# A change to a kernel

A Trainium2 kernel in raw Bass. Each change is traced through the code before it is run; then its result is given, and at the end why.

## The inputs

From the reference program:

~~~python
kernel_name = 'mk_conv_preact_d1_conv_nchw128_r4_0f927a'
~~~

The reference program's inputs, by name, type and shape:

~~~text
x: float32 [2, 32, 64, 64]
L0_conv_e0b0c1: float32 [32, 32, 3, 3]
L0_conv_e0b0c2: float32 [32, 32, 3, 3]
L0_conv_e0b1c1: float32 [32, 32, 3, 3]
L0_conv_e0b1c2: float32 [32, 32, 3, 3]
L0_conv_e1b0c1: float32 [32, 32, 3, 3]
L0_conv_e1b0c2: float32 [32, 32, 3, 3]
L0_conv_e1b0ds: float32 [32, 32, 1, 1]
L0_conv_e1b1c1: float32 [32, 32, 3, 3]
L0_conv_e1b1c2: float32 [32, 32, 3, 3]
L0_conv_e2b0c1: float32 [32, 32, 3, 3]
L0_conv_e2b0c2: float32 [32, 32, 3, 3]
L0_conv_e2b0ds: float32 [32, 32, 1, 1]
L0_conv_e2b1c1: float32 [32, 32, 3, 3]
L0_conv_e2b1c2: float32 [32, 32, 3, 3]
L0_conv_dec0w: float32 [32, 32, 2, 2]
L0_conv_dec1w: float32 [32, 32, 2, 2]
~~~

## The kernel

This version passes the check below.

~~~python
from contextlib import ExitStack
import concourse.bass as bass
from concourse import mybir
F32 = mybir.dt.float32
F32R = mybir.dt.float32r
BF16 = mybir.dt.bfloat16
ACT = mybir.ActivationFunctionType
ALU = mybir.AluOpType
IMAGES, CH, SIDE = 2, 32, 64
P = 4 * CH
BLOCKS = [SIDE // 2, SIDE // 4, SIDE // 8]
FRONT = [2, 2, 1]
EVEN_ROWS = [f + b + 1 for f, b in zip(FRONT, BLOCKS)]
EVEN_COLS = [38, 22, 12]
ODD_ROWS = [b + 1 for b in BLOCKS]
ODD_COLS = [b + 2 for b in BLOCKS]
BN_SCALE = float(1.0 / (1.0 + 0.001) ** 0.5)
GN_EPS = 1e-5
BANK = 512
BANKS = 8
STATS = 6
STATS_ROWS = [(0, 10), (10, 12), (22, 10)]
VALUES = STATS * len(STATS_ROWS)
NORM_ROWS = [(0, 12), (12, 20)]
LEAD = 1
FILL = 2
WARM_UP = [18, 11]
RAW_SLOTS = 4
RELU_SLOTS = 4
WEIGHTS = [
    ("e0b0c1", 4, BN_SCALE), ("e0b0c2", 4, BN_SCALE), ("e0b1c1", 4, BN_SCALE), ("e0b1c2", 4, BN_SCALE),
    ("e1b0c1", 9, BN_SCALE), ("e1b0c2", 4, BN_SCALE), ("e1b0ds", 1, BN_SCALE),
    ("e1b1c1", 4, BN_SCALE), ("e1b1c2", 4, BN_SCALE),
    ("e2b0c1", 9, BN_SCALE), ("e2b0c2", 4, BN_SCALE), ("e2b0ds", 1, BN_SCALE),
    ("e2b1c1", 4, BN_SCALE), ("e2b1c2", 4, BN_SCALE),
    ("dec0w", 4, BN_SCALE), ("dec1w", 4, BN_SCALE ** 3),
]
W_INDEX = {name: k for k, (name, _, _) in enumerate(WEIGHTS)}
class Stage:
    def __init__(self, name, kind, level, rows, residual=None, shortcut=None):
        self.name, self.kind, self.level, self.rows = name, kind, level, rows
        self.residual, self.shortcut = residual, shortcut
        self.together = level == 2 or kind in ("dec0", "dec1")
        self.direct = level > 0
        if kind in ("dec0", "dec1"):
            self.total = 2 if kind == "dec0" else 8
            return
        self.total = ODD_ROWS[level] if kind in ("odd", "down") else BLOCKS[level]
STAGES = [
    Stage("e0b0c1", "odd", 0, 11),
    Stage("e0b0c2", "even", 0, 16, residual="normed"),
    Stage("e0b1c1", "odd", 0, 11),
    Stage("e0b1c2", "even", 0, 16, residual="block0"),
    Stage("e1b0c1", "down", 1, 17),
    Stage("e1b0c2", "even", 1, 16, shortcut="e1b0ds"),
    Stage("e1b1c1", "odd", 1, 17),
    Stage("e1b1c2", "even", 1, 16, shortcut="identity"),
    Stage("e2b0c1", "down", 2, 9),
    Stage("e2b0c2", "even", 2, 8, shortcut="e2b0ds"),
    Stage("e2b1c1", "odd", 2, 9),
    Stage("e2b1c2", "even", 2, 8, shortcut="identity"),
    Stage("dec0w", "dec0", 1, 1),
    Stage("dec1w", "dec1", 0, 1),
]
class Piece:
    def __init__(self, stage, index, images, row, rows):
        self.stage, self.index, self.images, self.row, self.rows = stage, index, images, row, rows
def cut_pieces():
    pieces = []
    for s, stage in enumerate(STAGES):
        for images in [range(IMAGES)] if stage.together else [range(i, i + 1) for i in range(IMAGES)]:
            for row in range(0, stage.total, stage.rows):
                pieces.append(Piece(s, len(pieces), images, row, min(stage.rows, stage.total - row)))
    return pieces
PIECES = cut_pieces()
def last_piece(stage, images, last_row):
    return max(p.index for p in PIECES if p.stage == stage and p.images[0] <= images[-1]
               and images[0] <= p.images[-1] and p.row <= last_row)
def last_row_read(piece):
    stage = STAGES[piece.stage]
    end = piece.row + piece.rows - 1
    if stage.kind == "odd":
        return min(end, BLOCKS[stage.level] - 1)
    if stage.kind == "down":
        return min(2 * end, BLOCKS[stage.level - 1] - 1)
    if stage.kind == "even":
        return end + 1
    return BLOCKS[2] - 1 if stage.kind == "dec0" else piece.row // 4
def build(nc, x, consts, weights, out):
    ctx = ExitStack()
    with ctx:
        def sb(name, shape, dt=F32):
            return ctx.enter_context(nc.sbuf_tensor(name, shape, dt))
        def sem(name):
            return ctx.enter_context(nc.semaphore(name))
        x_sb = sb("x_sb", [P, IMAGES, 32, 32])
        normed = sb("normed", [P, IMAGES, 32, 32])
        block0 = sb("block0", [P, IMAGES, 32, 32])
        skip0 = sb("skip0", [P, 8, IMAGES, 2, 8, 8])
        skip1 = sb("skip1", [P, 2, IMAGES, 2, 8, 8])
        result = sb("result", [P, 8, IMAGES * 2 * 64])
        even = [sb(f"even{v}", [P, 2, IMAGES, EVEN_ROWS[v], EVEN_COLS[v]], F32R) for v in range(3)]
        odd = [sb(f"odd{v}", [P, 2, IMAGES, ODD_ROWS[v], ODD_COLS[v]], F32R) for v in range(3)]
        up = sb("up", [P, 2, 2, IMAGES * 2 * 64], F32R)
        corner = [sb(f"corner{v}", [P, 2, IMAGES, BLOCKS[v], BLOCKS[v]], F32R) for v in (1, 2)]
        inside = [sb(f"inside{v}", [P, IMAGES if v == 2 else 1, ODD_ROWS[v], ODD_COLS[v]]) for v in range(3)]
        zeros = sb("zeros", [P, BANK], BF16)
        relu = sb("relu", [P, RELU_SLOTS, BANK])
        raw = sb("raw", [P, RAW_SLOTS, 9, P])
        w_sb = [sb(f"w_{n}", [P, 2, m, P], F32R) for n, m, _ in WEIGHTS]
        same_channel = sb("same_channel", [P, P + 4])
        quad_mask = same_channel[:, P:P + 4]
        eye = sb("eye", [P, P])
        eye_r = sb("eye_r", [P, P], F32R)
        stats = sb("stats", [P, IMAGES, VALUES])
        spread = sb("spread", [P, IMAGES, 4, VALUES])
        moments = sb("moments", [P, IMAGES, 2])
        eps4 = sb("eps4", [P, 2])
        scratch = sb("scratch", [P, IMAGES, 8])
        psum = ctx.enter_context(nc.psum_tensor("psum", [P, BANKS, BANK], F32))
        const_loaded = sem("const_loaded")
        eye_loaded = sem("eye_loaded")
        x_loaded = [[sem(f"x_loaded{i}_{h}") for h in range(len(STATS_ROWS))] for i in range(IMAGES)]
        w_loaded = [sem(f"w_loaded_{n}") for n, _, _ in WEIGHTS]
        zeros_set = sem("zeros_set")
        eye_ready = sem("eye_ready")
        ground_set = sem("ground_set")
        norm_step = sem("norm_step")
        stats_spread = sem("stats_spread")
        stats_summed = sem("stats_summed")
        moments_ready = sem("moments_ready")
        deviation = sem("deviation")
        scale_ready = sem("scale_ready")
        norm_ready = sem("norm_ready")
        norm_hi_first = sem("norm_hi_first")
        norm_hi = sem("norm_hi")
        norm_lo_first = sem("norm_lo_first")
        norm_lo = sem("norm_lo")
        w_hi = sem("w_hi")
        w_scaled = sem("w_scaled")
        w_lo_first = sem("w_lo_first")
        w_lo = sem("w_lo")
        summed = sem("summed")
        relu_ready = sem("relu_ready")
        hi_ready = sem("hi_ready")
        lo_ready = sem("lo_ready")
        lo_kept = sem("lo_kept")
        hi_direct = sem("hi_direct")
        lo_direct = sem("lo_direct")
        up_lo_second = sem("up_lo_second")
        corner_ready = sem("corner_ready")
        skip1_ready = sem("skip1_ready")
        skip0_scaled = sem("skip0_scaled")
        skip0_added = sem("skip0_added")
        skip0_ready = sem("skip0_ready")
        result_ready = sem("result_ready")
        stored = sem("stored")
        def wait_w_lo(engine, k):
            if k == 0:
                engine.wait_ge(w_lo_first, 2)
            else:
                engine.wait_ge(w_lo, k)
        def even_inside(level, half, images, row, rows):
            f, b = FRONT[level], BLOCKS[level]
            at = even[level][:, half, images[0]:images[-1] + 1, f + row:f + row + rows, f:f + b]
            return at if len(images) > 1 else at[:, 0]
        def made_by(piece, half):
            stage = STAGES[piece.stage]
            if piece is DEC0[1] and half:
                return up_lo_second
            if stage.direct:
                return lo_direct if half else hi_direct
            if half == 0:
                return hi_ready
            return lo_ready if stage.residual is None else lo_kept
        def wait_half(engine, index, half):
            signal = made_by(PIECES[index], half)
            engine.wait_ge(signal, sum(made_by(p, half) is signal for p in PIECES[:index + 1]))
        def bank_of(piece):
            return psum[:, piece.index % BANKS, :]
        def blocks_in(flat, piece):
            stage = STAGES[piece.stage]
            cols = ODD_COLS[stage.level] if stage.kind in ("odd", "down") else BLOCKS[stage.level]
            count = len(piece.images)
            if count == 1:
                return flat[:, 0:piece.rows * cols].rearrange("p (r c) -> p r c", c=cols)
            return flat[:, 0:count * piece.rows * cols].rearrange("p (i r c) -> p i r c", i=count, c=cols)
        def fp32_of(piece):
            if STAGES[piece.stage].kind == "dec0":
                return relu[:, piece.index % RELU_SLOTS, 0:256]
            if STAGES[piece.stage].residual is not None:
                return block0[:, piece.images[0], piece.row:piece.row + piece.rows, :]
            return blocks_in(relu[:, piece.index % RELU_SLOTS, :], piece)
        def split_of(piece, half):
            stage = STAGES[piece.stage]
            if stage.kind == "dec0":
                return up[:, half, piece.row]
            if stage.kind in ("odd", "down"):
                at = odd[stage.level][:, half, piece.images[0]:piece.images[-1] + 1,
                                      piece.row:piece.row + piece.rows, :]
                return at if len(piece.images) > 1 else at[:, 0]
            return even_inside(stage.level, half, piece.images, piece.row, piece.rows)
        def up_lo(engine, piece, signal):
            engine.wait_ge(relu_ready, piece.index + 1)
            wait_half(engine, piece.index, 0)
            engine.tensor_tensor(split_of(piece, 1), fp32_of(piece), split_of(piece, 0).bitcast(F32),
                                 ALU.subtract).then_inc(signal, 1)
        LEVEL0 = [p for p in PIECES if STAGES[p.stage].level == 0 and STAGES[p.stage].kind != "dec1"]
        LAST = [p for p in PIECES if STAGES[p.stage].kind == "dec1"]
        DEC0 = [p for p in PIECES if STAGES[p.stage].kind == "dec0"]
        last_of = {stage.name: last_piece(s, range(IMAGES), stage.total - 1) for s, stage in enumerate(STAGES)}
        scaled = result[:].rearrange("p n c -> p (n c)")[:, 0:4 * P].rearrange("p (m c) -> p m c", m=4)
        block = ctx.enter_context(nc.Block())
        @block.sync
        def _(sp):
            def load_x(image):
                for n, (row, rows) in enumerate(STATS_ROWS):
                    sp.dma_start(x_sb[:, image, row:row + rows, :],
                                 x[:, image, row:row + rows, :]).then_inc(x_loaded[image][n], 16)
            load_x(0)
            sp.dma_start(same_channel[:], consts[:, 0:P + 4]).then_inc(const_loaded, 16)
            for k, (name, products, _) in enumerate(WEIGHTS):
                if k >= RAW_SLOTS:
                    wait_w_lo(sp, k - RAW_SLOTS)
                sp.dma_start(raw[:, k % RAW_SLOTS, 0:products, :], weights[k][:]).then_inc(w_loaded[k], 16)
                if k == 0:
                    load_x(1)
                if k == 1:
                    sp.dma_start(eye[:], consts[:, P + 4:]).then_inc(eye_loaded, 16)
            stores = [(0, 1), (1, 1), (2, 2), (4, 2), (6, 2)]
            for first, count in stores:
                sp.wait_ge(result_ready, first + count)
                sp.dma_start(out[:, first:first + count], result[:, first:first + count]).then_inc(stored, 16)
            sp.wait_ge(stored, 16 * len(stores))
        @block.gpsimd
        def _(pool):
            for v in range(3):
                f, b = FRONT[v], BLOCKS[v]
                maps = even[v][:].bitcast(F32).rearrange("p h i r c -> p (h i) r c")
                pool.memset(maps[:, :, 0:f, :], 0.0)
                pool.memset(maps[:, :, f + b:, :], 0.0)
                pool.memset(maps[:, :, f:f + b, 0:f], 0.0)
                pool.memset(maps[:, :, f:f + b, f + b:], 0.0).then_inc(zeros_set, 1)
            pool.wait_ge(w_hi, 1)
            pool.wait_ge(w_scaled, 1)
            for half in range(2):
                at = slice(2 * half, 2 * half + 2)
                pool.tensor_tensor(w_sb[0][:, 1, at], scaled[:, at], w_sb[0][:, 0, at].bitcast(F32),
                                   ALU.subtract).then_inc(w_lo_first, 1)
            for image in range(IMAGES):
                row, rows = NORM_ROWS[1]
                pool.wait_ge(norm_ready, (image + 1) * len(NORM_ROWS))
                pool.wait_ge(norm_hi, image + 1)
                pool.tensor_tensor(even_inside(0, 1, [image], row, rows), normed[:, image, row:row + rows, :],
                                   even_inside(0, 0, [image], row, rows).bitcast(F32),
                                   ALU.subtract).then_inc(norm_lo, 1)
            for piece in LEVEL0:
                if STAGES[piece.stage].residual is None:
                    wait_half(pool, piece.index, 0)
                    pool.tensor_tensor(split_of(piece, 1), fp32_of(piece), split_of(piece, 0).bitcast(F32),
                                       ALU.subtract).then_inc(lo_ready, 1)
            for image in range(IMAGES):
                pool.wait_ge(skip0_scaled, image + 1)
                pool.tensor_tensor(normed[:, image], normed[:, image], x_sb[:, image], ALU.add).then_inc(skip0_added, 1)
            wait_half(pool, last_of["e1b1c2"], 1)
            for q in range(4):
                i, j = q // 2, q % 2
                hi, lo = [even_inside(1, half, range(IMAGES), 0, BLOCKS[1])[:, :, i::2, j::2].bitcast(F32)
                          for half in range(2)]
                last = pool.tensor_tensor(skip1[:, i, :, j], hi, lo, ALU.add)
            last.then_inc(skip1_ready, 1)
            up_lo(pool, DEC0[1], up_lo_second)
        @block.scalar
        def _(act):
            def weights_hi(k):
                _, products, scale = WEIGHTS[k]
                act.wait_ge(w_loaded[k], 16)
                act.activation(w_sb[k][:, 0], raw[:, k % RAW_SLOTS, 0:products, :], ACT.Copy,
                               scale=scale).then_inc(w_hi, 1)
            def gather_corners(level, images):
                f, b = FRONT[level - 1], BLOCKS[level - 1]
                for q in range(4):
                    i, j = q // 2, q % 2
                    source = even[level - 1][0:CH, :, images[0]:images[-1] + 1, f + i:f + b:2, f + j:f + b:2]
                    target = corner[level - 1][CH * q:CH * q + CH, :, images[0]:images[-1] + 1]
                    if len(images) > 1:
                        source, target = [t.rearrange("p h i r c -> p (h i) r c") for t in (source, target)]
                    else:
                        source, target = source[:, :, 0], target[:, :, 0]
                    last = act.activation(target, source.bitcast(F32), ACT.Copy)
                last.then_inc(corner_ready, 1)
            act.wait_ge(ground_set, 1)
            act.activation(scratch[:, 0, 7:8], eps4[:, 0:1], ACT.Sqrt)
            weights_hi(0)
            for image in range(IMAGES):
                act.wait_ge(moments_ready, image + 1)
                act.activation(scratch[:, image, 0:1], moments[:, image, 1:2], ACT.Sqrt,
                               bias=eps4[:, 0:1], scale=4.0).then_inc(deviation, 1)
                if image == 0:
                    act.activation(scaled, raw[:, 0, 0:4, :], ACT.Copy, scale=BN_SCALE).then_inc(w_scaled, 1)
                act.wait_ge(scale_ready, image + 1)
                if image == 0:
                    act.wait_ge(zeros_set, 3)
                row, rows = NORM_ROWS[1]
                act.activation(even_inside(0, 0, [image], row, rows), x_sb[:, image, row:row + rows, :],
                               ACT.Identity, bias=scratch[:, image, 6:7],
                               scale=scratch[:, image, 5:6]).then_inc(norm_hi, 1)
            act.wait_ge(eye_loaded, 16)
            act.activation(eye_r[:], eye[:], ACT.Copy).then_inc(eye_ready, 1)
            for piece in LEVEL0:
                act.wait_ge(relu_ready, piece.index + 1)
                act.activation(split_of(piece, 0), fp32_of(piece), ACT.Relu).then_inc(hi_ready, 1)
                if piece.index + 1 < len(WEIGHTS):
                    weights_hi(piece.index + 1)
            for image in range(IMAGES):
                wait_half(act, last_of["e0b1c2"], 1)
                gather_corners(1, [image])
            for image in range(IMAGES):
                act.activation(normed[:, image], block0[:, image], ACT.Relu, scale=BN_SCALE).then_inc(skip0_scaled, 1)
            wait_half(act, last_of["e1b1c2"], 1)
            gather_corners(2, range(IMAGES))
            for image in range(IMAGES):
                act.wait_ge(skip0_added, image + 1)
                for q in range(4):
                    for i in range(2):
                        row = 2 * i + q // 2
                        source = normed[:, image, row::4, q % 2::2].rearrange("p a (b j) -> p a j b", j=2)
                        target = skip0[:, 4 * i + q, image].rearrange("p j a b -> p a j b")
                        last = act.activation(target, source, ACT.Copy)
                last.then_inc(skip0_ready, 1)
        @block.vector
        def _(dve):
            steps = [0]
            def step(instruction):
                steps[0] += 1
                instruction.then_inc(norm_step, 1)
                dve.wait_ge(norm_step, steps[0])
            def weights_lo(k):
                _, products, scale = WEIGHTS[k]
                dve.wait_ge(w_hi, k + 1)
                dve.scalar_tensor_tensor(out=w_sb[k][:, 1], in0=raw[:, k % RAW_SLOTS, 0:products, :], scalar=scale,
                                         in1=w_sb[k][:, 0].bitcast(F32), op0=ALU.mult,
                                         op1=ALU.subtract).then_inc(w_lo, 1)
            def norm(image):
                for n, (row, rows) in enumerate(STATS_ROWS):
                    dve.wait_ge(x_loaded[image][n], 16)
                    last = dve.bn_stats(stats[:, image, STATS * n:STATS * (n + 1)], x_sb[:, image, row:row + rows, :])
                step(last)
                if image == 0:
                    dve.wait_ge(const_loaded, 16)
                dve.tensor_tensor(spread[:, image], stats[:, image].unsqueeze(1).to_broadcast([P, 4, VALUES]),
                                  quad_mask.unsqueeze(2).to_broadcast([P, 4, VALUES]),
                                  ALU.mult).then_inc(stats_spread, 1)
                dve.wait_ge(stats_summed, image + 1)
                dve.bn_aggr(moments[:, image], psum[:, BANKS - 1, 0:4 * VALUES]).then_inc(moments_ready, 1)
                mean, s = moments[:, image, 0:1], scratch[:, image]
                dve.wait_ge(moments_ready, image + 1)
                step(dve.tensor_scalar(s[:, 1:2], moments[:, image, 1:2], 4.0, 4.0 * GN_EPS, ALU.mult, ALU.add))
                step(dve.reciprocal(s[:, 3:4], s[:, 1:2]))
                dve.wait_ge(deviation, image + 1)
                step(dve.reciprocal(s[:, 2:3], s[:, 0:1]))
                step(dve.scalar_tensor_tensor(out=s[:, 5:6], in0=s[:, 3:4], scalar=s[:, 0:1], in1=s[:, 2:3],
                                              op0=ALU.mult, op1=ALU.add))
                if image == 0:
                    dve.wait_ge(zeros_set, 1)
                row, rows = NORM_ROWS[0]
                dve.tensor_scalar(even_inside(0, 0, [image], row, rows), x_sb[:, image, row:row + rows, :], mean,
                                  s[:, 5:6], ALU.subtract, ALU.mult).then_inc(norm_hi_first, 1)
                dve.tensor_scalar(s[:, 6:7], s[:, 5:6], mean, -1.0, ALU.mult, ALU.mult).then_inc(scale_ready, 1)
                for n, (row, rows) in enumerate(NORM_ROWS):
                    dve.tensor_scalar(normed[:, image, row:row + rows, :], x_sb[:, image, row:row + rows, :], mean,
                                      s[:, 5:6], ALU.subtract, ALU.mult).then_inc(norm_ready, 1)
                    if n == 0:
                        dve.wait_ge(norm_hi_first, image + 1)
                        dve.wait_ge(norm_ready, image * len(NORM_ROWS) + 1)
                        dve.tensor_tensor(even_inside(0, 1, [image], row, rows), normed[:, image, row:row + rows, :],
                                          even_inside(0, 0, [image], row, rows).bitcast(F32),
                                          ALU.subtract).then_inc(norm_lo_first, 1)
            dve.memset(zeros[:], 0.0)
            dve.memset(eps4[:], 4.0 * GN_EPS).then_inc(ground_set, 1)
            def masks(levels):
                for v in levels:
                    last = dve.memset(inside[v][:], 1.0)
                step(last)
                for v in levels:
                    b = BLOCKS[v]
                    for m in range(IMAGES if v == 2 else 1):
                        mask = inside[v][:, m]
                        dve.memset(mask[0:64, 0, 0:b + 1], 0.0)
                        dve.memset(mask[64:128, b, 0:b + 1], 0.0)
                        dve.memset(mask[:, :, b + 1:], 0.0)
                        for i in range(2):
                            dve.memset(mask[64 * i:64 * i + 32, 1 - i:b + 1 - i, 0:1], 0.0)
                            last = dve.memset(mask[64 * i + 32:64 * i + 64, 1 - i:b + 1 - i, b:b + 1], 0.0)
                step(last)
            masks([0])
            norm(0)
            norm(1)
            masks([1, 2])
            for piece in PIECES[:DEC0[0].index]:
                stage = STAGES[piece.stage]
                image, rows = piece.images[0], slice(piece.row, piece.row + piece.rows)
                dve.wait_ge(summed, piece.index + 1)
                sums = blocks_in(bank_of(piece), piece)
                if stage.residual is None and piece.index >= RELU_SLOTS:
                    before = PIECES[piece.index - RELU_SLOTS]
                    wait_half(dve, before.index, 1)
                if stage.kind in ("odd", "down"):
                    mask = inside[stage.level][:] if len(piece.images) > 1 else inside[stage.level][:, 0, rows, :]
                for target, signal in ([(split_of(piece, 0), hi_direct)] if stage.direct else []) + \
                        [(fp32_of(piece), relu_ready)]:
                    if stage.kind in ("odd", "down"):
                        last = dve.scalar_tensor_tensor(out=target, in0=sums, scalar=0.0, in1=mask,
                                                        op0=ALU.max, op1=ALU.mult)
                    elif stage.residual == "normed":
                        last = dve.tensor_tensor(target, normed[:, image, rows, :], sums, ALU.add)
                    elif stage.residual == "block0":
                        last = dve.scalar_tensor_tensor(out=target, in0=block0[:, image, rows, :], scalar=0.0,
                                                        in1=sums, op0=ALU.max, op1=ALU.add)
                    else:
                        last = dve.tensor_scalar(target, sums, 0.0, None, ALU.max)
                    last.then_inc(signal, 1)
                if 0 < piece.index < len(WEIGHTS):
                    weights_lo(piece.index)
                if stage.direct:
                    wait_half(dve, piece.index, 0)
                    dve.wait_ge(relu_ready, piece.index + 1)
                    dve.tensor_tensor(split_of(piece, 1), fp32_of(piece), split_of(piece, 0).bitcast(F32),
                                      ALU.subtract).then_inc(lo_direct, 1)
                elif stage.residual is not None:
                    wait_half(dve, piece.index, 0)
                    dve.scalar_tensor_tensor(out=split_of(piece, 1), in0=fp32_of(piece), scalar=0.0,
                                             in1=split_of(piece, 0).bitcast(F32), op0=ALU.max,
                                             op1=ALU.subtract).then_inc(lo_kept, 1)
            dve.wait_ge(skip1_ready, 1)
            for piece in DEC0:
                dve.wait_ge(summed, piece.index + 1)
                wait_half(dve, piece.index - RELU_SLOTS, 1)
                for target, signal in [(split_of(piece, 0), hi_direct), (fp32_of(piece), relu_ready)]:
                    dve.scalar_tensor_tensor(out=target, in0=bank_of(piece)[:, 0:256], scalar=0.0,
                                             in1=skip1[:, piece.row].rearrange("p i j a b -> p (i j a b)"),
                                             op0=ALU.max, op1=ALU.add).then_inc(signal, 1)
                if piece.row == 0:
                    up_lo(dve, piece, lo_direct)
            dve.wait_ge(skip0_ready, IMAGES)
            for piece in LAST:
                dve.wait_ge(summed, piece.index + 1)
                dve.scalar_tensor_tensor(out=result[:, piece.row], in0=bank_of(piece)[:, 0:256], scalar=0.0,
                                         in1=skip0[:, piece.row].rearrange("p i j a b -> p (i j a b)"),
                                         op0=ALU.max, op1=ALU.add).then_inc(result_ready, 1)
        @block.tensor
        def _(pe):
            def products(target, terms, first=True, final=True):
                for n, (w, moving) in enumerate(terms):
                    last = pe.matmul(target, w, moving, start=(first and n == 0),
                                     stop=(final and n == len(terms) - 1))
                return last
            def wait_source(piece, half):
                last = last_row_read(piece)
                if piece.stage == 0:
                    second = last >= NORM_ROWS[1][0]
                    pe.wait_ge(norm_lo_first if half else norm_hi_first, piece.images[0] + 1)
                    if second:
                        pe.wait_ge(norm_lo if half else norm_hi, piece.images[0] + 1)
                else:
                    wait_half(pe, last_piece(piece.stage - 1, piece.images, last), half)
            def sum_stats(image):
                pe.wait_ge(stats_spread, image + 1)
                pe.matmul(psum[:, BANKS - 1, 0:4 * VALUES], same_channel[:, 0:P],
                          spread[:, image].rearrange("p q s -> p (q s)"),
                          start=True, stop=True).then_inc(stats_summed, 1)
            def warm_up(count, bank=BANKS - 2):
                for _ in range(count):
                    pe.matmul(psum[:, bank, 0:256], zeros[:, 0:P], zeros[:, 0:256], start=True, stop=True)
            pe.wait_ge(ground_set, 1)
            warm_up(WARM_UP[0])
            pe.wait_ge(const_loaded, 16)
            sum_stats(0)
            warm_up(WARM_UP[1])
            pe.wait_ge(zeros_set, 3)
            for piece in PIECES[:DEC0[0].index]:
                stage = STAGES[piece.stage]
                k = W_INDEX[stage.name]
                w = w_sb[k]
                images, level = piece.images, stage.level
                at = slice(images[0], images[-1] + 1)
                if piece.index >= BANKS:
                    pe.wait_ge(relu_ready, piece.index - BANKS + 1)
                target = blocks_in(bank_of(piece), piece)
                terms = []
                if stage.shortcut == "identity":
                    if piece.row == 0 and level == 1:
                        pe.wait_ge(eye_ready, 1)
                    terms = [(eye_r[:], even_inside(level, half, images, piece.row, piece.rows)) for half in range(2)]
                elif stage.shortcut is not None:
                    wait_w_lo(pe, W_INDEX[stage.shortcut])
                    pe.wait_ge(corner_ready, images[0] + 1 if level == 1 else IMAGES + 1)
                    ds = w_sb[W_INDEX[stage.shortcut]]
                    hi, lo = [corner[level - 1][:, half, at] for half in range(2)]
                    if len(images) == 1:
                        hi, lo = hi[:, 0], lo[:, 0]
                    terms = [(ds[:, 0, 0], hi), (ds[:, 1, 0], hi), (ds[:, 0, 0], lo)]
                started = len(terms) > 0
                if started:
                    products(target, terms, final=False)
                if stage.kind == "even":
                    source, origin, stride, shifts, cols = odd[level], 0, 1, 2, BLOCKS[level]
                elif stage.kind == "odd":
                    source, origin, stride, shifts, cols = even[level], FRONT[level] - 1, 1, 2, ODD_COLS[level]
                else:
                    source, origin, stride, shifts, cols = even[level - 1], FRONT[level - 1] - 2, 2, 3, ODD_COLS[level]
                def moving(half, s):
                    r = origin + stride * piece.row + s // shifts
                    c = origin + s % shifts
                    blocks = source[:, half, at, r:r + stride * (piece.rows - 1) + 1:stride,
                                    c:c + stride * (cols - 1) + 1:stride]
                    return blocks if len(images) > 1 else blocks[:, 0]
                pe.wait_ge(w_hi, k + 1)
                if level == 2:
                    pe.wait_ge(relu_ready, piece.index + 2 - BANKS)
                    warm_up(FILL, (piece.index + 1) % BANKS)
                wait_source(piece, 0)
                products(target, [(w[:, 0, s], moving(0, s)) for s in range(shifts ** 2)],
                         first=not started, final=False)
                if piece.index == 0:
                    pe.wait_ge(w_lo_first, 1)
                    products(target, [(w[:, 1, s], moving(0, s)) for s in range(2)], first=False, final=False)
                    pe.wait_ge(w_lo_first, 2)
                    products(target, [(w[:, 1, s], moving(0, s)) for s in range(2, 4)], first=False, final=False)
                else:
                    wait_w_lo(pe, k)
                    products(target, [(w[:, 1, s], moving(0, s)) for s in range(shifts ** 2)],
                             first=False, final=False)
                if piece.index == 1:
                    sum_stats(1)
                wait_source(piece, 1)
                products(target, [(w[:, 0, s], moving(1, s)) for s in range(shifts ** 2)],
                         first=False).then_inc(summed, 1)
            w = w_sb[W_INDEX["dec0w"]]
            hi, lo = [even_inside(2, half, range(IMAGES), 0, BLOCKS[2]) for half in range(2)]
            groups = [(piece, j) for piece in DEC0 for j in range(2)]
            def dec0_target(piece, j):
                return bank_of(piece)[:, 0:256].rearrange("p (i j a b) -> p i j a b", i=IMAGES, j=2, a=8)[:, :, j]
            wait_w_lo(pe, W_INDEX["dec0w"])
            pe.wait_ge(relu_ready, DEC0[0].index + 1 - BANKS)
            warm_up(FILL, DEC0[0].index % BANKS)
            wait_source(DEC0[0], 0)
            for n in range(len(groups) + LEAD):
                if n < len(groups):
                    piece, j = groups[n]
                    q = 2 * piece.row + j
                    if j == 0:
                        pe.wait_ge(relu_ready, piece.index - BANKS + 1)
                    pe.matmul(dec0_target(piece, j), w[:, 0, q], hi, start=(j == 0), stop=False,
                              skip_group_check=True)
                    pe.matmul(dec0_target(piece, j), w[:, 1, q], hi, start=False, stop=False,
                              skip_group_check=True)
                if n >= LEAD:
                    piece, j = groups[n - LEAD]
                    if n == LEAD:
                        wait_source(piece, 1)
                    last = pe.matmul(dec0_target(piece, j), w[:, 0, 2 * piece.row + j], lo, start=False, stop=(j == 1),
                                     skip_group_check=True)
                    if j == 1:
                        last.then_inc(summed, 1)
            w = w_sb[W_INDEX["dec1w"]]
            wait_w_lo(pe, W_INDEX["dec1w"])
            pe.wait_ge(relu_ready, LAST[0].index + 1 - BANKS)
            warm_up(FILL, LAST[0].index % BANKS)
            for n in range(len(LAST) + LEAD):
                if n < len(LAST):
                    piece = LAST[n]
                    pe.wait_ge(relu_ready, piece.index - BANKS + 1)
                    wait_source(piece, 0)
                    hi = up[:, 0, piece.row // 4]
                    products(bank_of(piece)[:, 0:256], [(w[:, part, piece.row % 4], hi) for part in range(2)],
                             final=False)
                if n >= LEAD:
                    piece = LAST[n - LEAD]
                    wait_source(piece, 1)
                    products(bank_of(piece)[:, 0:256], [(w[:, 0, piece.row % 4], up[:, 1, piece.row // 4])],
                             first=False).then_inc(summed, 1)
def blocks_of(image_map):
    n, c, h, w = image_map.shape
    return image_map.reshape(n, c, h // 2, 2, w // 2, 2).transpose(3, 5, 1, 0, 2, 4).reshape(4 * c, n, h // 2, w // 2)
def conv_blocks(w, stride):
    import numpy as np
    shifts = stride + 1
    packed = np.zeros((2, 2, w.shape[1], shifts, shifts, 2, 2, w.shape[0]), w.dtype)
    for i, s, o in np.ndindex(2, shifts, 2):
        dy = 2 * s + i - stride * o - (stride - 1)
        for j, t, p in np.ndindex(2, shifts, 2):
            dx = 2 * t + j - stride * p - (stride - 1)
            if 0 <= dy < 3 and 0 <= dx < 3:
                packed[i, j, :, s, t, o, p, :] = w[:, :, dy, dx].T
    return packed.reshape(4 * w.shape[1], shifts * shifts, 4 * w.shape[0])
def shortcut_blocks(w):
    import numpy as np
    packed = np.zeros((4, w.shape[1], 1, 4, w.shape[0]), w.dtype)
    for q in range(4):
        packed[q, :, 0, q, :] = w[:, :, 0, 0].T
    return packed.reshape(4 * w.shape[1], 1, 4 * w.shape[0])
def deconv_blocks(w):
    import numpy as np
    packed = np.zeros((4, w.shape[0], 4, 4 * w.shape[1]), w.dtype)
    for q in range(4):
        packed[q, :, q, :] = w.transpose(0, 2, 3, 1).reshape(w.shape[0], -1)
    return packed.reshape(4 * w.shape[0], 4, 4 * w.shape[1])
def kernel(**inputs):
    import numpy as np
    import concourse.bacc as bacc
    from concourse.bass_utils import run_bass_kernel_spmd
    arrays = {"x_in": np.ascontiguousarray(blocks_of(np.asarray(inputs["x"])))}
    part = np.arange(P)
    consts = np.zeros((P, 2 * P + 4), np.float32)
    consts[:, 0:P] = part[:, None] % CH == part[None, :] % CH
    consts[:, P:P + 4] = part[:, None] // CH == np.arange(4)[None, :]
    consts[:, P + 4:] = part[:, None] == part[None, :]
    arrays["consts_in"] = consts
    for name, _, _ in WEIGHTS:
        w = np.asarray(inputs["L0_conv_" + name])
        if name.startswith("dec"):
            packed = deconv_blocks(w)
        elif name.endswith("ds"):
            packed = shortcut_blocks(w)
        else:
            packed = conv_blocks(w, 2 if name in ("e1b0c1", "e2b0c1") else 1)
        arrays[name + "_in"] = np.ascontiguousarray(packed)
    nc = bacc.Bacc("TRN2", target_bir_lowering=False, num_devices=1)
    ap = {n: nc.dram_tensor(n, a.shape, F32, kind="ExternalInput").ap() for n, a in arrays.items()}
    out = nc.dram_tensor("out", (P, 8, IMAGES * 2 * 64), F32, kind="ExternalOutput").ap()
    build(nc, ap["x_in"], ap["consts_in"], [ap[n + "_in"] for n, _, _ in WEIGHTS], out)
    got = run_bass_kernel_spmd(nc, [arrays], core_ids=[0]).results[0]["out"]
    got = got.reshape(2, 2, CH, 2, 2, 2, IMAGES, 2, 8, 8)
    return np.ascontiguousarray(got.transpose(6, 2, 8, 3, 4, 0, 9, 7, 5, 1).reshape(IMAGES, CH, SIDE, SIDE))
~~~

## The check

Each version is built for the chip and then run in the instruction-level simulator with its race detector on. The run must end, and the outputs must be finite and agree with the reference within bounds. A version can fail by a data race, a semaphore race, a deadlock, NaN or inf, wrong values, a read of memory that it has not written, or a refusal by the build. The simulator fills memory that was never written with NaN and refuses most reads of bytes that still belong to an earlier tile. The race detector takes semaphore waits and drains, with what follows from them, as order. Queue order serves between TensorE's matmuls and transposes, except in the row-tile case below; on another engine it does not order a compute instruction's write after an earlier compute instruction's read, whatever the distance. It also counts as data races, when nothing orders them, two engines on one PSUM bank and 32-partition quadrant, reads included; two matmuls from different row tiles of one tiling mode into one bank and quadrant; and two Pool instructions in which different Q7 cores both read or both write the same 16 partitions, the cores being counted from each operand's start partition. A wait on an engine's compute instruction covers its earlier compute instructions. Most reads of SBUF or PSUM bytes last written under another tensor's name are refused, padding included.

## Change 1, to the kernel above

~~~diff
--- before.py
+++ after.py
@@ -29,13 +29,20 @@
 RELU_SLOTS = 4
 WEIGHTS = [
     ("e0b0c1", 4, BN_SCALE), ("e0b0c2", 4, BN_SCALE), ("e0b1c1", 4, BN_SCALE), ("e0b1c2", 4, BN_SCALE),
-    ("e1b0c1", 9, BN_SCALE), ("e1b0c2", 4, BN_SCALE), ("e1b0ds", 1, BN_SCALE),
+    ("e1b0c1", 7, BN_SCALE), ("e1b0c2", 4, BN_SCALE), ("e1b0ds", 1, BN_SCALE),
     ("e1b1c1", 4, BN_SCALE), ("e1b1c2", 4, BN_SCALE),
     ("e2b0c1", 9, BN_SCALE), ("e2b0c2", 4, BN_SCALE), ("e2b0ds", 1, BN_SCALE),
     ("e2b1c1", 4, BN_SCALE), ("e2b1c2", 4, BN_SCALE),
     ("dec0w", 4, BN_SCALE), ("dec1w", 4, BN_SCALE ** 3),
 ]
+STAGE_NAMES = [w[0] for w in WEIGHTS if not w[0].endswith("ds")]
+STAGE = {name: s for s, name in enumerate(STAGE_NAMES)}
 W_INDEX = {name: k for k, (name, _, _) in enumerate(WEIGHTS)}
+WHOLE = [(1, 1), (1, 2), (2, 1), (2, 2), (0, 0)]
+SIDES = [(0, 0, 2 * CH, 2 * CH, (0, 1)), (0, 2 * CH, 2 * CH, 2 * CH, (0, 2)),
+         (1, 0, CH, CH, (1, 0)), (1, CH, 3 * CH, CH, (1, 0)),
+         (1, 2 * CH, CH, CH, (2, 0)), (1, 3 * CH, 3 * CH, CH, (2, 0))]
+SIDES_BY_ACT = SIDES[:4]
 class Stage:
     def __init__(self, name, kind, level, rows, residual=None, shortcut=None):
         self.name, self.kind, self.level, self.rows = name, kind, level, rows
@@ -62,6 +69,7 @@
     Stage("dec0w", "dec0", 1, 1),
     Stage("dec1w", "dec1", 0, 1),
 ]
+RELU_WIDTH = STAGES[0].rows * ODD_COLS[0]
 class Piece:
     def __init__(self, stage, index, images, row, rows):
         self.stage, self.index, self.images, self.row, self.rows = stage, index, images, row, rows
@@ -101,19 +109,18 @@
         result = sb("result", [P, 8, IMAGES * 2 * 64])
         even = [sb(f"even{v}", [P, 2, IMAGES, EVEN_ROWS[v], EVEN_COLS[v]], F32R) for v in range(3)]
         odd = [sb(f"odd{v}", [P, 2, IMAGES, ODD_ROWS[v], ODD_COLS[v]], F32R) for v in range(3)]
-        up = sb("up", [P, 2, 2, IMAGES * 2 * 64], F32R)
         corner = [sb(f"corner{v}", [P, 2, IMAGES, BLOCKS[v], BLOCKS[v]], F32R) for v in (1, 2)]
+        sides = sb("sides", [P, 2, 2, IMAGES, ODD_ROWS[1], ODD_COLS[1]], F32R)
+        up = corner[0][:].rearrange("p h i r c -> p h (i r c)").rearrange("p h (q n) -> p h q n", q=2)
         inside = [sb(f"inside{v}", [P, IMAGES if v == 2 else 1, ODD_ROWS[v], ODD_COLS[v]]) for v in range(3)]
-        zeros = sb("zeros", [P, BANK], BF16)
-        relu = sb("relu", [P, RELU_SLOTS, BANK])
+        zeros = sb("zeros", [P, BANK // 2], BF16)
+        relu = sb("relu", [P, RELU_SLOTS, RELU_WIDTH])
         raw = sb("raw", [P, RAW_SLOTS, 9, P])
         w_sb = [sb(f"w_{n}", [P, 2, m, P], F32R) for n, m, _ in WEIGHTS]
         same_channel = sb("same_channel", [P, P + 4])
         quad_mask = same_channel[:, P:P + 4]
-        eye = sb("eye", [P, P])
         eye_r = sb("eye_r", [P, P], F32R)
         stats = sb("stats", [P, IMAGES, VALUES])
-        spread = sb("spread", [P, IMAGES, 4, VALUES])
         moments = sb("moments", [P, IMAGES, 2])
         eps4 = sb("eps4", [P, 2])
         scratch = sb("scratch", [P, IMAGES, 8])
@@ -148,6 +155,8 @@
         hi_direct = sem("hi_direct")
         lo_direct = sem("lo_direct")
         up_lo_second = sem("up_lo_second")
+        sides_by_act = sem("sides_by_act")
+        sides_by_dve = sem("sides_by_dve")
         corner_ready = sem("corner_ready")
         skip1_ready = sem("skip1_ready")
         skip0_scaled = sem("skip0_scaled")
@@ -205,11 +214,20 @@
             wait_half(engine, piece.index, 0)
             engine.tensor_tensor(split_of(piece, 1), fp32_of(piece), split_of(piece, 0).bitcast(F32),
                                  ALU.subtract).then_inc(signal, 1)
+        def side_copy(image, copy):
+            side, to, start, count, (sy, sx) = copy
+            f = FRONT[0] - 2
+            source = even[0][start:start + count, :, image, f + sy:f + sy + 2 * ODD_ROWS[1] - 1:2,
+                             f + sx:f + sx + 2 * ODD_COLS[1] - 1:2]
+            return sides[to:to + count, side, :, image], source.bitcast(F32)
         LEVEL0 = [p for p in PIECES if STAGES[p.stage].level == 0 and STAGES[p.stage].kind != "dec1"]
         LAST = [p for p in PIECES if STAGES[p.stage].kind == "dec1"]
         DEC0 = [p for p in PIECES if STAGES[p.stage].kind == "dec0"]
         last_of = {stage.name: last_piece(s, range(IMAGES), stage.total - 1) for s, stage in enumerate(STAGES)}
-        scaled = result[:].rearrange("p n c -> p (n c)")[:, 0:4 * P].rearrange("p (m c) -> p m c", m=4)
+        spare = result[:].rearrange("p n c -> p (n c)")
+        scaled = spare[:, 0:4 * P].rearrange("p (m c) -> p m c", m=4)
+        eye = spare[:, 4 * P:5 * P]
+        spread = spare[:, 5 * P:5 * P + IMAGES * 4 * VALUES].rearrange("p (i q s) -> p i q s", i=IMAGES, q=4)
         block = ctx.enter_context(nc.Block())
         @block.sync
         def _(sp):
@@ -226,7 +244,7 @@
                 if k == 0:
                     load_x(1)
                 if k == 1:
-                    sp.dma_start(eye[:], consts[:, P + 4:]).then_inc(eye_loaded, 16)
+                    sp.dma_start(eye, consts[:, P + 4:]).then_inc(eye_loaded, 16)
             stores = [(0, 1), (1, 1), (2, 2), (4, 2), (6, 2)]
             for first, count in stores:
                 sp.wait_ge(result_ready, first + count)
@@ -289,6 +307,12 @@
                         source, target = source[:, :, 0], target[:, :, 0]
                     last = act.activation(target, source.bitcast(F32), ACT.Copy)
                 last.then_inc(corner_ready, 1)
+            def gather_sides(image):
+                wait_half(act, last_piece(STAGE["e0b1c2"], [image], BLOCKS[0] - 1), 1)
+                for copy in SIDES_BY_ACT:
+                    target, source = side_copy(image, copy)
+                    last = act.activation(target, source, ACT.Copy)
+                last.then_inc(sides_by_act, 1)
             act.wait_ge(ground_set, 1)
             act.activation(scratch[:, 0, 7:8], eps4[:, 0:1], ACT.Sqrt)
             weights_hi(0)
@@ -306,12 +330,15 @@
                                ACT.Identity, bias=scratch[:, image, 6:7],
                                scale=scratch[:, image, 5:6]).then_inc(norm_hi, 1)
             act.wait_ge(eye_loaded, 16)
-            act.activation(eye_r[:], eye[:], ACT.Copy).then_inc(eye_ready, 1)
+            act.activation(eye_r[:], eye, ACT.Copy).then_inc(eye_ready, 1)
             for piece in LEVEL0:
                 act.wait_ge(relu_ready, piece.index + 1)
                 act.activation(split_of(piece, 0), fp32_of(piece), ACT.Relu).then_inc(hi_ready, 1)
                 if piece.index + 1 < len(WEIGHTS):
                     weights_hi(piece.index + 1)
+                if piece is LEVEL0[-2]:
+                    gather_sides(0)
+            gather_sides(1)
             for image in range(IMAGES):
                 wait_half(act, last_of["e0b1c2"], 1)
                 gather_corners(1, [image])
@@ -432,6 +459,11 @@
                     dve.scalar_tensor_tensor(out=split_of(piece, 1), in0=fp32_of(piece), scalar=0.0,
                                              in1=split_of(piece, 0).bitcast(F32), op0=ALU.max,
                                              op1=ALU.subtract).then_inc(lo_kept, 1)
+                if piece.index == last_piece(STAGE["e0b1c2"], [image], BLOCKS[0] - 1):
+                    wait_half(dve, piece.index, 1)
+                    for copy in SIDES[len(SIDES_BY_ACT):]:
+                        last = dve.tensor_copy(*side_copy(image, copy))
+                    last.then_inc(sides_by_dve, 1)
             dve.wait_ge(skip1_ready, 1)
             for piece in DEC0:
                 dve.wait_ge(summed, piece.index + 1)
@@ -516,6 +548,21 @@
                                     c:c + stride * (cols - 1) + 1:stride]
                     return blocks if len(images) > 1 else blocks[:, 0]
                 pe.wait_ge(w_hi, k + 1)
+                if stage.name == "e1b0c1":
+                    at_image = images[0]
+                    wait_source(piece, 0)
+                    wait_w_lo(pe, k)
+                    whole = [[moving(half, shifts * sy + sx) for sy, sx in WHOLE] for half in range(2)]
+                    products(target, [(w[:, part, n], m) for part in range(2) for n, m in enumerate(whole[0])],
+                             final=False)
+                    wait_source(piece, 1)
+                    products(target, [(w[:, 0, n], m) for n, m in enumerate(whole[1])], first=False, final=False)
+                    pe.wait_ge(sides_by_act, at_image + 1)
+                    pe.wait_ge(sides_by_dve, at_image + 1)
+                    products(target, [(w[:, part, len(WHOLE) + side], sides[:, side, half, at_image])
+                                      for side in range(2) for part, half in ((0, 0), (1, 0), (0, 1))],
+                             first=False).then_inc(summed, 1)
+                    continue
                 if level == 2:
                     pe.wait_ge(relu_ready, piece.index + 2 - BANKS)
                     warm_up(FILL, (piece.index + 1) % BANKS)
@@ -594,6 +641,13 @@
             if 0 <= dy < 3 and 0 <= dx < 3:
                 packed[i, j, :, s, t, o, p, :] = w[:, :, dy, dx].T
     return packed.reshape(4 * w.shape[1], shifts * shifts, 4 * w.shape[0])
+def pack_sides(packed):
+    import numpy as np
+    whole = [packed[:, 3 * sy + sx] for sy, sx in WHOLE]
+    pairs = np.zeros((P, 2, P), packed.dtype)
+    for side, to, start, count, (sy, sx) in SIDES:
+        pairs[to:to + count, side] = packed[start:start + count, 3 * sy + sx]
+    return np.concatenate([np.stack(whole, 1), pairs], 1)
 def shortcut_blocks(w):
     import numpy as np
     packed = np.zeros((4, w.shape[1], 1, 4, w.shape[0]), w.dtype)
@@ -625,6 +679,8 @@
             packed = shortcut_blocks(w)
         else:
             packed = conv_blocks(w, 2 if name in ("e1b0c1", "e2b0c1") else 1)
+            if name == "e1b0c1":
+                packed = pack_sides(packed)
         arrays[name + "_in"] = np.ascontiguousarray(packed)
     nc = bacc.Bacc("TRN2", target_bir_lowering=False, num_devices=1)
     ap = {n: nc.dram_tensor(n, a.shape, F32, kind="ExternalInput").ap() for n, a in arrays.items()}
~~~

### Trace

1. The diff, hunk by hunk.
- WEIGHTS: e1b0c1 drops from 9 to 7 products. New STAGE_NAMES, STAGE, WHOLE, SIDES, SIDES_BY_ACT.
- RELU_WIDTH is 11*34 = 374.
- Buffers: `up` becomes a view of corner[0]. `sides` is new. zeros and relu shrink. The eye and spread tensors go.
- Semaphores sides_by_act and sides_by_dve are new.
- side_copy is new. spare, eye and spread become views of result.
- sync: the eye DMA targets the view.
- scalar: gather_sides(0) and gather_sides(1), and the eye read.
- vector: two side copies after pieces 17 and 19.
- tensor: a separate branch for e1b0c1, ending in `continue`.
- host: pack_sides.

2. Do the SIDES entries cover every nonzero weight? In conv_blocks with stride 2, dy = 2s+i-2o-1. For s=0, i=0 gives a negative dy, so only i=1 counts. Partitions are (i, j, channel), so i=1 is 64..127 and j=1 is 32..63 plus 96..127. Shifts (0,1) and (0,2) need 64..127, which are the side 0 entries. Shifts (1,0) and (2,0) need 32..63 and 96..127, which are the four side 1 entries. (0,0) stays in WHOLE, with (1,1), (1,2), (2,1), (2,2). That is nine shifts, each counted once. pack_sides puts the same start/count rows at the same `to`, so weights and data agree. Output is (P,5,P) joined to (P,2,P) = (P,7,P), as the DMA into raw[:, slot, 0:7] needs.

3. Geometry of side_copy. f = 0. Rows run sy : sy+33 : 2, giving 17; for sy=2 the last is 34, inside EVEN_ROWS[0] = 35. Columns run sx : sx+35 : 2, giving 18; for sx=2 the last is 36, inside 38. moving() has r = sy, c = sx and the same steps, so both address the same elements. Source and target are each [count, 2, 17, 18], three free dims, the form that gather_corners uses for one image. Starts 0, 32, 64 and 96 with 32 or 64 partitions fit the quadrants. Each copy has one tensor input, so the two-quadrant warning for Vector does not arise. tensor_copy receives (target, source) in the right order, writing F32R from F32. Those values were already rounded when written.

4. Is `sides` fully written before reading? Side 0 gets 0..63 and 64..127 from ACT. Side 1 gets 0..31 and 32..63 from ACT, and 64..95 and 96..127 from DVE. PE waits `sides_by_act, at_image + 1` and `sides_by_dve, at_image + 1`. Each increment sits on the last copy of its engine, so it covers the earlier ones. Images have separate bytes, and nothing is overwritten.

5. Piece numbers: stage 0 holds 0..5, stage 1 6..9, stage 2 10..15, stage 3 16..19 (image 0 is 16, 17), stage 4 20, 21. STAGE["e0b1c2"] = 3 matches STAGES. LEVEL0[-2] is piece 18. gather_sides(0) waits lo_kept for piece 17, count 4+2 = 6. Is ACT's own hi write visible to it? The Trainium skill's VectorE page says the same-engine read-after-write needs a semaphore, ScalarE's accumulator included. DVE's lo op for 17 waited hi_ready of 17, and ACT waits that lo op, so the chain returns to ACT and covers its hi write. gather_sides(1) waits 8, for piece 19, likewise. The DVE copies follow `wait_half(dve, piece.index, 1)` and an earlier wait on hi_ready, so both halves are ordered.

6. The copies also read halo zeros. Pool memsets wrote them. ACT waited zeros_set 3 and DVE zeros_set 1; the first increment is for v=0, which is even[0]. Every halo row and column is covered: 0:f, f+b: and both column margins.

7. Can the copies race with writes to even[0]? While DVE copies image 0 after 17, ACT may write image 1 for 18 and 19. The addresses interleave by half, but the bytes are disjoint: the image index differs. Nothing writes image 0 of even[0] after piece 17. PE reads may coincide with reads.

8. Deadlock? PE 20 needs sides_by_act 1. ACT reaches it after relu_ready 19, which needs summed for 18, issued by PE before 20. DVE's copies after 17 need only hi_ready 17 and its own lo. PE 21 needs the image 1 copies, which need piece 19 only. ACT then goes on to corners and skips as before. No cycle.

9. The PE branch. k = 4; `w_hi, k + 1` is waited before it, and wait_w_lo(4) inside. WHOLE gives 10 matmuls with start on the first, 5 with the lo moving half after wait_source(piece, 1), then 6 on sides with stop on the last, which increments summed. Each moving operand is [128,17,18] = 306 columns, equal to target and under 512. Side weights index 5 and 6 of 7. `continue` skips the level 2 fill and the piece 1 sum_stats, neither of which concerns 20 or 21. The relu_ready wait for bank reuse stands above it.

10. `up` over corner[0]. Size 2*512 elements per partition splits as h, q, 256, matching 2*2*256. Last reader of corner[0] is e1b0c2 on PE. DVE writes up only after summed of a dec0 piece, a later PE instruction. ACT's corner writes come before via corner_ready. Pool's up_lo waits relu_ready and hi_direct of DEC0[1], later still. Level 2 corners live in corner[1]. Reads of `up` by dec1 follow its own writes, under the same tensor name.

11. Views of result: scaled 0..511, eye 512..639, spread 640..783, disjoint and inside 2048. eye: DMA, then ACT waits eye_loaded and copies. spread: DVE writes, PE reads after stats_spread, DVE waits stats_summed. Final result rows 2 and 3 overlap these. DVE's late waits on summed and skip0_ready cover PE's spread reads and ACT's eye read, and through ACT the DMA. Pool's read of scaled is covered through w_lo_first and PE. The stores follow result_ready, so no scratch value leaves.

12. Widths. relu needs 374 at level 0, 306 at level 1, 180 at level 2 odd, 256 for dec0: all within 374. zeros is read to 256 at most, its full new width. raw keeps 9 products for e2b0c1.

13. Space in bytes per partition: removed up 4096, eye 512, spread 576, zeros 512, relu 2208, e1b0c1 2048, total 9952. Added sides 2*2*2*306*4 = 9792. The total falls by 160, so the build has no new pressure. Two more semaphores stay below the 256 on the core, of which some are reserved.

14. Weighing: no fault was found. The riskiest new access is ACT's and DVE's reading of even[0] image 0 into sides while image 1 is being written. It is closed by `wait_half(act, last_piece(STAGE["e0b1c2"], [image], BLOCKS[0] - 1), 1)`, its DVE counterpart and the disjoint image index. Sums differ only in order. The forecast is a pass, with small doubt over the builder's view of the new operands.

Verdict before the run: it passes the check (chance of passing: 90 in 100).

### Result

The version passed the check.

## Why change 1 passed

A near version failed with a data race:

~~~text
RaceCondition: Serialization hazard (Pool instruction with Q7 core 2 reading SBUF partitions 32-47 then Pool instruction with Q7 core 0 reading SBUF partitions 32-47): the earlier instruction is Pool instruction #33 and engine Pool is only synchronized with Pool instructions through #30 when the current instruction issues; two Q7 cores both reading, or both writing, the same 16 SBUF partitions at the same time can corrupt data and hang the Pool engine (seen on trn2 hardware). Make the Pool engine wait for the earlier instruction's completion before it issues the current one.
Earlier instruction:
[cut]
~~~

From that version to this one:

~~~diff
--- before.py
+++ after.py
@@ -157,5 +157,5 @@
         up_lo_second = sem("up_lo_second")
         sides_by_act = sem("sides_by_act")
-        sides_by_pool = sem("sides_by_pool")
+        sides_by_dve = sem("sides_by_dve")
         corner_ready = sem("corner_ready")
         skip1_ready = sem("skip1_ready")
@@ -278,10 +278,4 @@
                     pool.tensor_tensor(split_of(piece, 1), fp32_of(piece), split_of(piece, 0).bitcast(F32),
                                        ALU.subtract).then_inc(lo_ready, 1)
-            for image in range(IMAGES):
-                wait_half(pool, last_piece(STAGE["e0b1c2"], [image], BLOCKS[0] - 1), 1)
-                for copy in SIDES[len(SIDES_BY_ACT):]:
-                    target, source = side_copy(image, copy)
-                    last = pool.tensor_copy(target, source)
-                last.then_inc(sides_by_pool, 1)
             for image in range(IMAGES):
                 pool.wait_ge(skip0_scaled, image + 1)
@@ -466,4 +460,9 @@
                                              in1=split_of(piece, 0).bitcast(F32), op0=ALU.max,
                                              op1=ALU.subtract).then_inc(lo_kept, 1)
+                if piece.index == last_piece(STAGE["e0b1c2"], [image], BLOCKS[0] - 1):
+                    wait_half(dve, piece.index, 1)
+                    for copy in SIDES[len(SIDES_BY_ACT):]:
+                        last = dve.tensor_copy(*side_copy(image, copy))
+                    last.then_inc(sides_by_dve, 1)
             dve.wait_ge(skip1_ready, 1)
             for piece in DEC0:
@@ -560,5 +559,5 @@
                     products(target, [(w[:, 0, n], m) for n, m in enumerate(whole[1])], first=False, final=False)
                     pe.wait_ge(sides_by_act, at_image + 1)
-                    pe.wait_ge(sides_by_pool, at_image + 1)
+                    pe.wait_ge(sides_by_dve, at_image + 1)
                     products(target, [(w[:, part, len(WHOLE) + side], sides[:, side, half, at_image])
                                       for side in range(2) for part, half in ((0, 0), (1, 0), (0, 1))],
~~~

The fragile place is who performs the last two side copies, since they start at source partitions 32 and 96. The near version ran them on Pool with `pool.tensor_copy(target, source)`. The message states the rule: two Q7 cores reading the same 16 partitions need a completion wait between them. Cores count from the operand's start, so the copy from partition 32 puts core 0 on 32-47, where an earlier full-width instruction has core 2.

The message leaves the earlier instruction cut. It is likely the `lo_ready` subtract of piece 15. Waiting on `lo_kept` for piece 17 implies only `e0b1c1` pieces 10 to 12 of image 0, through PE's `wait_half(pe, last_piece(piece.stage - 1, piece.images, last), half)`. Pieces 13 to 15 stay uncovered, which fits "#33" against "through #30".

This version issues `dve.tensor_copy(*side_copy(image, copy))`, so no Q7 core takes part. `wait_half(dve, piece.index, 1)` orders the halves just written: the lo write itself waited for ACT's hi write. PE waits for both side semaphores before reading `sides`.

The trace in hindsight. The forecast was right. Steps 4 and 5 decide it, by tying every band of `sides` to a writer and a wait. The Q7 hazard is never weighed, as no side copy is on Pool here.

Step 7 is false: "While DVE copies image 0 after 17, ACT may write image 1 for 18 and 19". ACT waits `relu_ready` 19 and 20 for those, increments of DVE instructions queued behind the copies. Only ACT's `gather_sides(0)`, after piece 18, can overlap image 1 writes, by DVE. Step 14 repeats this for DVE.

Step 11 is incomplete: "Final result rows 2 and 3 overlap these" fits eye and spread (512..783), while `scaled` (0..511) lies in rows 0 and 1. The pass settles step 14's doubt over the new operands for the build and simulator only; a chip is not run.

To carry over. When copies that start at a partition other than 0 are given to Pool next to full-width Pool instructions, work out each operand's cores from its start partition and check that the wait in front covers the last earlier Pool instruction, including those of the other image.
